# A change to a kernel

A Trainium2 kernel in raw Bass. Each change is traced through the code before it is run; then its result is given, and at the end why.

## The inputs

From the reference program:

~~~python
kernel_name = 'mk_cond_resid_d2_seqx_r4_e851e7'
~~~

The reference program's inputs, by name, type and shape:

~~~text
x: float32 [32, 256, 256]
cond_1024: float32 [32, 256]
L0_cond_router_W: float32 [512, 8]
L0_cond_router_bias: float32 [8]
L0_cond_w1: float32 [256, 512]
L0_cond_w3: float32 [256, 512]
L0_cond_w2: float32 [512, 256]
L0_cond_W1e: float32 [8, 256, 256]
L0_cond_W2e: float32 [8, 256, 256]
L1_cond_W: float32 [256, 512]
L1_cond_b: float32 [256]
L1_cond_alpha: float32 [256]
~~~

## The kernel

This version passes the check below. Parts that the changes do not touch are left out, as marked.

~~~python
from contextlib import ExitStack
import concourse.bass as bass
from concourse import mybir
F32 = mybir.dt.float32
F16 = mybir.dt.float16
I32 = mybir.dt.int32
ALU = mybir.AluOpType
ACT = mybir.ActivationFunctionType
AX_X = mybir.AxisListType.X
P = 128
TOPK = 2
N_SHARED = 1
EXPERT, SHARED = "expert", "shared"
NPAIR = 12
UNITS = [(EXPERT, p) for p in range(NPAIR)] + [(SHARED, m) for m in range(8)]
NU = len(UNITS)
NSH = NU - NPAIR
DOWN_LAG = 2
STEP_AT = {}
for _u in range(NU):
    for _half in (0, 1):
        if (_u, _half) not in ((8, 1), (0, 1), (2, 1), (4, 1), (7, 1), (10, 1), (12, 1), (19, 1)):
            STEP_AT[(_u, _half)] = len(STEP_AT)
TOKENS, TURN_X, OUT, LOGITS, RANKS, FIRST = "tokens", "turn_x", "out", "logits", "ranks", "first"
MISC = {2: (TURN_X, 0), 3: (TURN_X, 1), 4: (TURN_X, 2), 5: (TURN_X, 3), 6: (LOGITS, 0), 7: (OUT, 3), 8: (OUT, 0),
        9: (RANKS, 0), 12: (OUT, 1), 18: (OUT, 2)}
OWN_TURN = 5
SPARE = []
for _u in range(NU):
    if _u + 1 < OWN_TURN:
        SPARE.append((TOKENS, _u + 1, _u))
    if _u in MISC:
        SPARE.append(MISC[_u] + (_u,))
SPARE.append((FIRST, 0, NU - 1))
TAKEN = 3.0e38
PAD = -3.0e38
FAR = 8192.0
N_ROUTER_CONST = 8
N_CONST = 16
N_ROUTE_LINKS = 11
MASK_LINK = 5
N_PLACE_LINKS = 11
SLOT_LINK = 10
def moe_gated_recurrence(nc, x, cond, router_w, router_b, w1, w3, w2, w1e, w2e, gate_w, gate_b, alpha, out):
    NB, T, C = x.shape
    E, _, HE = w1e.shape
    HS = w1.shape[1]
    KC = C // P
    TT = P // NB
    NJ = 8
    TS = NJ * TT
    TG = TS // 2
    G = TG * NB
    NS = T // TS
    HALF = TG // 2
    STEP = KC * NB
    MID = HS // P
    NT = 2 * NPAIR
    assert KC == 2 and HE == 2 * P and MID == 4 and E == 8 and NS == 8 and len(STEP_AT) == TS
    assert (NJ * P * TOPK + E * (P - 1)) // P <= NT
    WUP = 64.0
    UP = 0.5 * WUP
    WDN = 64.0
    MEAN = 0.5 / ((N_SHARED + TOPK) * WDN)
    x_slots = [nc.dram_tensor(f"x_slots_{n}", [NT * P, C], F32).ap() for n in ("even", "odd")]
    y_slots = [nc.dram_tensor(f"y_slots_{n}", [NT * P, C], F32).ap() for n in ("even", "odd")]
    x_in = x.rearrange("b (g j t) c -> g t b j c", j=NJ, t=TT)
    out_v = out.rearrange("b (g q j t) c -> g q t b j c", q=4, j=2, t=TT)
    with ExitStack() as ctx:
        def sb(name, shape, dt=F32):
            return ctx.enter_context(nc.sbuf_tensor(name, shape, dt))
        def sem(name):
            return ctx.enter_context(nc.semaphore(name))
        bank = [ctx.enter_context(nc.psum_tensor(f"bank{i}", [P, 512], F32)) for i in range(8)]
        RING = 3
# ... lines 76 to 79 left out
        HL = ("high", "low")
# ... lines 81 to 93 left out
        gb = sb("gb", [2, C], F16)
        ones2 = sb("ones2", [2, HALF * NB], F16)
        al = sb("al", [P, KC])
        leak = sb("leak", [P, KC])
        ident = sb("ident", [P, P])
        below = sb("below", [P, P], F16)
        ones16 = sb("ones16", [P, P], F16)
        cond_in = sb("cond_in", [NB, C])
        cond_t = sb("cond_t", [P, KC, TT, NB])
        cond_lg = sb("cond_lg", [P, E])
        rbias = sb("rbias", [P, E])
# ... lines 105 to 133 left out
        tile_end = sb("tile_end", [P, E])
        tile_base = sb("tile_base", [P, E])
        past = sb("past", [P, NT, E])
        owner_f = sb("owner_f", [P, NT])
        owner_c = sb("owner_c", [P, NT])
        owner = sb("owner", [P, 2, NPAIR], I32)
        slot = sb("slot", [P, NJ, E])
        slot_up = sb("slot_up", [P, NJ, E])
        slot_dn = sb("slot_dn", [P, NJ, E])
        top_slot = sb("top_slot", [P, NJ])
        low_slot = sb("low_slot", [P, NJ])
        is_top = sb("is_top", [P, NJ, E])
        is_low = sb("is_low", [P, NJ, E])
        gate_top = sb("gate_top", [P, NJ, E])
        gate_low = sb("gate_low", [P, NJ, E])
        where = sb("where", [P, 2, NJ, TOPK], I32)
        gate2 = sb("gate2", [P, 2, NJ, TOPK])
        NIN = 3
        x_pair = sb("x_pair", [P, NIN, 2, C])
        xe = [sb(f"xe_{h}", [P, 2, KC, 2 * P], F16) for h in HL]
        act32 = sb("act32", [P, 2, 512])
        NR = 4
        hid = [sb(f"hid_{h}", [P, NR, 512], F16) for h in HL]
        NYS = 3
        y_pair = sb("y_pair", [P, NYS, 2 * C])
        NYG = 4
        y_got = sb("y_got", [P, NYG, TOPK, C])
        r_part = sb("r_part", [P, NYG, C])
        r_sum = sb("r_sum", [P, NYG, C])
        half32 = sb("half32", [P, G])
        prod32 = sb("prod32", [P, 2, G])
        zq = sb("zq", [P, 2, TS, KC, NB])
        zs = [sb(f"zs_{h}", [P, 2, TG, KC, NB], F16) for h in HL]
        hist = sb("hist", [P, TS, KC, NB])
        hs = [sb(f"hs_{h}", [P, 2, KC, NB], F16) for h in HL]
        th = sb("th", [P, 2, KC, NB])
        gz = sb("gz", [P, KC, NB])
        rest = sb("rest", [P, KC, NB])
        pre = sb("pre", [P, 2, KC, NB])
        o_ch = sb("o_ch", [P, KC, HALF, NB])
        o_tok = sb("o_tok", [P, 2, 2, C])
        NSTAGE = 4
        stage = zq[:].rearrange("p a t k b -> p (a t k b)").rearrange("p (n w) -> p n w", n=NSTAGE)
        s_x = [sem("s_x_even"), sem("s_x_odd")]
        s_rw = sem("s_rw")
        s_rbias = sem("s_rbias")
        s_small = sem("s_small")
        s_cond = sem("s_cond")
        s_gw = sem("s_gw")
        s_stage = [sem(f"s_stage{i}") for i in range(NSTAGE)]
        s_ident = sem("s_ident")
        s_zero0 = sem("s_zero0")
        s_zero = [sem("s_zero_even"), sem("s_zero_odd")]
        s_const = sem("s_const")
        s_convhi = sem("s_convhi")
        s_conv = sem("s_conv")
        s_turn0 = sem("s_turn0")
        s_gwhi = sem("s_gwhi")
        s_gwlo = sem("s_gwlo")
        s_condt = sem("s_condt")
        s_clg_ps = sem("s_clg_ps")
        s_xin = [sem(f"s_xin{i}") for i in range(NIN)]
        s_xt = sem("s_xt")
        s_xehi = sem("s_xehi")
        s_xelo = sem("s_xelo")
        s_up = sem("s_up")
        s_tanh = sem("s_tanh")
        s_su = sem("s_su")
        s_prod = sem("s_prod")
        s_hi = sem("s_hi")
        s_lo = sem("s_lo")
        s_down = sem("s_down")
        s_ev = sem("s_ev")
        s_yw = [sem(f"s_yw{i}") for i in range(NYS)]
        s_got = [sem(f"s_got{i}") for i in range(NYG)]
        s_rp = sem("s_rp")
        s_r = sem("s_r")
        s_y = sem("s_y")
        s_z = sem("s_z")
        s_zhi = sem("s_zhi")
        s_zlo = sem("s_zlo")
        s_step = sem("s_step")
        s_th = sem("s_th")
        s_rest = sem("s_rest")
        s_gz = sem("s_gz")
        s_pre = sem("s_pre")
        s_h = sem("s_h")
        s_hhi = sem("s_hhi")
        s_hlo = sem("s_hlo")
        s_turnx = sem("s_turnx")
        s_xhi = sem("s_xhi")
        s_xlo = sem("s_xlo")
        s_lgps = sem("s_lgps")
        s_lg = sem("s_lg")
        s_sg = sem("s_sg")
        s_route = sem("s_route")
        s_comb = sem("s_comb")
        s_rkps = sem("s_rkps")
        s_rk = sem("s_rk")
        s_chain = sem("s_chain")
        s_placed = sem("s_placed")
        s_scat = sem("s_scat")
        s_fence = sem("s_fence")
        s_och = sem("s_och")
        s_turno = sem("s_turno")
        s_otok = sem("s_otok")
        s_out = [sem(f"s_out{i}") for i in range(4)]
        class Body:
            def __init__(self, g, n, half=None):
                self.g, self.n = g, n
                self.half = n // 2 if half is None else half
                self.units = 0 <= n < NS
                self.tail = 1 <= n <= NS
                self.prep = n + 1 < NS
                self.late = 2 <= n <= NS + 1
            def there(self, what, part, n):
                if what == OUT:
                    return (1 <= n <= NS) if part < 3 else (2 <= n <= NS + 1)
                if what == TOKENS:
                    return 0 <= n < NS
                return 0 <= n + 1 < NS
# ... lines 255 to 278 left out
        USES = []
# ... lines 280 to 283 left out
        USES_TO = -(-len(USES) // RING) * RING
        n_sha = [sum(k == SHARED for k, _ in UNITS[:u + 1]) for u in range(NU)]
        def loads(b):
            return b.half + (1 if b.n % 2 == 0 else 2)
        def turn_bank(b, i):
            return spare if b.n >= 0 else (y_ps[0], y_ps[1], gate_ps[0], spare)[i]
        def pair_bank(p):
            return y_ps[p % 2] if p >= OWN_TURN else spare
        def ring_bank(what, u):
            return ring[USES.index((what, u)) % RING]
# ... lines 294 to 311 left out
        CONV = [("w1e", i) for i in range(0, E, 2)] + [("w2e", i) for i in range(0, E, 2)]
        N_EXPERT_CONV = len(CONV)
        CONV += [("w13", 0), ("w13", 1), ("w2", 0)]
        CONV_SLOT = [-1] * N_EXPERT_CONV + [5, 7, 9]
        def conv_parts(key):
            kind, i = key
            if kind in ("w1e", "w2e"):
                src = (w1e if kind == "w1e" else w2e)[i:i + 2].rearrange("e (k p) h -> p e k h", p=P)
                dst = [w[:, i:i + 2] for w in (w1e_s if kind == "w1e" else w2e_s)]
                return src, [d.rearrange("p e k h -> p (e k h)") for d in dst], 2, 2, 256
            if kind == "w13":
                src, dst = (w1, w3)[i].rearrange("(k p) h -> p k h", p=P), [w[:, i] for w in w13_s]
                return src, [d.rearrange("p k h -> p (k h)") for d in dst], 1, KC, HS
            src, dst = w2.rearrange("(k p) h -> p k h", p=P), [w[:, :, :] for w in w2_s]
            return src, [d.rearrange("p k h -> p (k h)") for d in dst], 1, MID, C
        def run_bodies(eng, body):
            for n in range(2):
                body(Body(n, n))
            with eng.Fori(1, NS // 2 - 1) as i:
                body(Body(i * 2, 2, i))
                body(Body(i * 2 + 1, 3, i))
            for n in range(NS - 2, NS + 2):
                body(Body(n, n))
        def bcast(ap):
            return ap[:].rearrange("p (j a) -> p j a", a=1).broadcast_to([P, NJ, E])
        def every_tile(ap):
            return ap[:].rearrange("p (a e) -> p a e", a=1).broadcast_to([P, NJ, E])
        def flat(ap):
            return ap.rearrange("p t k b -> p (t k b)")
        def flat3(ap):
            return ap.rearrange("p k b -> p (k b)")
        def gate_sums(s):
            at_col = (s % HALF) * STEP
            return gate_ps[(s // HALF) % 2][:, at_col:at_col + STEP]
        block = ctx.enter_context(nc.Block())
        @block.sync
        def _(sp):
            def load_x(g, par):
                for t in range(TT):
                    sp.dma_start(x_tok[NB * t:NB * (t + 1), par, :, :], x_in[g, t]).then_inc(s_x[par], 16)
            def load_weight(n):
                src, _, a, k, w = conv_parts(CONV[n])
                if n >= NSTAGE:
                    sp.wait_ge(s_conv, n - NSTAGE + 1)
                dst = stage[:, n % NSTAGE, 0:a * k * w]
                if a == 1:
                    sp.dma_start(dst.rearrange("p (k w) -> p k w", k=k), src).then_inc(s_stage[n % NSTAGE], 16)
                else:
                    sp.dma_start(dst.rearrange("p (a k w) -> p a k w", a=a, k=k), src
                                 ).then_inc(s_stage[n % NSTAGE], 16)
            def load_pair(par, p):
                sp.dma_start(x_pair[:, p % NIN], x_slots[par][2 * p * P:(2 * p + 2) * P, :].rearrange(
                    "(i p) c -> p i c", p=P)).then_inc(s_xin[p % NIN], 16)
            def next_section(b):
                sp.wait_ge(s_scat, (b.g + 2) * (16 * TOPK * NJ))
                for p in range(NIN):
                    if b.n >= 0:
                        sp.wait_ge(s_xt, b.g * NPAIR + NPAIR - NIN + p + 1)
                    load_pair((b.n + 1) % 2, p)
            def store(g, part):
                sp.wait_ge(s_otok, g * 4 + part + 1)
                for t in range(TT):
                    sp.dma_start(out_v[g, part, t], o_tok[NB * t:NB * (t + 1), part % 2, :, :]
                                 ).then_inc(s_out[part], 16)
            def body(b):
                for u in range(NU):
# ... lines 378 to 382 left out
                    if b.units and 0 <= u - DOWN_LAG < NPAIR:
                        p = u - DOWN_LAG
                        sp.wait_ge(s_ev, b.g * NPAIR + p + 1)
                        sp.dma_start(y_slots[b.n % 2][2 * p * P:(2 * p + 2) * P, :].rearrange("(i p) c -> p i c", p=P),
                                     y_pair[:, p % NYS].rearrange("p (i c) -> p i c", i=2)).then_inc(s_yw[p % NYS], 16)
                    if MISC.get(u, (None,))[0] == OUT and b.there(*MISC[u], b.n):
                        part = MISC[u][1]
                        store(b.g - (2 if part == 3 else 1), part)
# ... lines 391 to 393 left out
            for n in range(len(CONV)):
                if n == NSTAGE:
                    for k in range(KC):
                        sp.dma_start(al[:, k:k + 1], alpha.rearrange("(k p a) -> k p a", p=P, a=1)[k]
# ... lines 398 to 410 left out
        def _(pool):
# ... lines 412 to 423 left out
            def clear_slots(par):
                pool.dma_start(x_slots[par].rearrange("(a p i) c -> p a (i c)", p=P, i=2),
                               zeros[:].rearrange("p (a c) -> p a c", a=1).broadcast_to([P, NPAIR, 2 * C])
                               ).then_inc(s_zero[par], 16)
# ... lines 428 to 430 left out
            FENCES = 6
            SCAT_FIRST = 5
            def pass_fence(count):
                pool.wait_ge(s_fence, count)
                nc.gpsimd.tensor_tensor(fence_pool[:], zeros[:, 0:1], zeros[:, 1:2], ALU.mult).then_inc(s_fence, 1)
            def at_slots(dram, par, j, k):
                return bass.IndirectOffsetOnAxis(ap=where[:, par, j, k:k + 1], axis=0)
            def scatter(b):
                par = (b.n + 1) % 2
                pool.wait_ge(s_x[par], loads(b) * (16 * TT))
                pool.wait_ge(s_chain, (b.g + 1) * N_PLACE_LINKS + SLOT_LINK)
                if b.n == 0:
                    pool.wait_ge(s_zero[1], 16)
                pass_fence(b.g * FENCES + 1)
                scatter_tiles(par, range(0, SCAT_FIRST))
            def scatter_tiles(par, tiles):
                for j in tiles:
                    for k in range(TOPK):
                        pool.indirect_dma_start(x_slots[par], at_slots(x_slots, par, j, k), x_tok[:, par, j, :], None
                                                ).then_inc(s_scat, 16)
            def gather(b, j):
                par = b.n % 2
                for k in range(TOPK):
                    pool.indirect_dma_start(y_got[:, j % NYG, k, :], None, y_slots[par], at_slots(y_slots, par, j, k)
                                            ).then_inc(s_got[j % NYG], 16)
            def body(b):
                if b.prep:
# ... lines 458 to 460 left out
                if b.units:
# ... lines 462 to 465 left out
                    pass_fence(b.g * FENCES + 2)
                    for j in range(NYG):
                        gather(b, j)
                    if b.prep:
                        scatter_tiles((b.n + 1) % 2, range(SCAT_FIRST, NJ))
                    for j in range(NYG, NJ):
                        pool.wait_ge(s_r, b.g * NJ + j - NYG + 1)
                        pass_fence(b.g * FENCES + 3 + j - NYG)
                        gather(b, j)
            pool.wait_ge(s_zero[0], 16)
# ... lines 476 to 482 left out
        def _(act):
# ... lines 484 to 488 left out
            def act_turn_x(b, i):
                g, par = b.g + 1, (b.n + 1) % 2
                half, kc = i // KC, i % KC
                act.wait_ge(s_turnx, g * 4 + i + 1)
                if b.n >= 1:
                    act.wait_ge(s_z, (b.g * 2 - 1 + half) * KC)
                    act.wait_ge(s_up, b.g * NU)
                cols = slice(half * G, (half + 1) * G)
                src = turn_bank(b, i)
                nc.scalar.activation(xq[:, par, kc, cols], src[:], ACT.Copy, scale=0.5)
                nc.scalar.activation(xs[0][:, par, kc, cols], src[:], ACT.Copy, scale=0.5).then_inc(s_xhi, 1)
            def act_sigmoid(b):
                act.wait_ge(s_lg, b.g + 2)
                if b.n >= 0:
                    act.wait_ge(s_comb, b.g + 1)
                nc.scalar.activation(sg[:], lg[:], ACT.Sigmoid).then_inc(s_sg, 1)
                nc.scalar.preload_act_table(ACT.Gelu)
            def act_out(b, part):
                g = b.g - (2 if part == 3 else 1)
                n = b.n - (2 if part == 3 else 1)
                act.wait_ge(s_turno, g * 4 + part + 1)
                if part >= 2:
                    act.wait_ge(s_out[part - 2], (g + 1) * (16 * TT))
                elif n >= 1:
                    act.wait_ge(s_out[part + 2], g * (16 * TT))
                nc.scalar.activation(o_tok[:, part % 2].rearrange("p j c -> p (j c)"),
                                     spare[:], ACT.Copy).then_inc(s_otok, 1)
            def pair_high(b, p, ahead=0):
                g, n = b.g + ahead, b.n + ahead
                act.wait_ge(s_xt, g * NPAIR + p + 1)
                if p >= 2:
                    act.wait_ge(s_up, g * NU + p - 1)
                elif n > 0:
                    act.wait_ge(s_up, g * NU - NU + NPAIR - 2 + p + 1)
                nc.scalar.activation(xe[0][:, p % 2].rearrange("p k s -> p (k s)"), pair_bank(p)[:], ACT.Copy, scale=0.5
                                     ).then_inc(s_xehi, 1)
            def hid_free(b, u):
                if b.n > 0 or u >= NR:
                    act.wait_ge(s_down, b.g * NU + u - NR + 1)
            def gelu(b, u):
                act.wait_ge(s_up, b.g * NU + u + 1)
                if u >= 2:
                    act.wait_ge(s_lo, b.g * NU + u - 1)
                elif b.n > 0:
                    act.wait_ge(s_lo, b.g * NU - NU + NPAIR - 2 + u + 1)
                src = ring_bank("up", u)
                nc.scalar.activation(act32[:, u % 2], src[:], ACT.Gelu, scale=1.0 / UP)
                hid_free(b, u)
                nc.scalar.activation(hid[0][:, u % NR], src[:], ACT.Gelu, scale=1.0 / UP).then_inc(s_hi, 1)
            def result(b, p):
                act.wait_ge(s_down, b.g * NU + p + 1)
                if p >= NYS or b.n > 0:
                    act.wait_ge(s_yw[p % NYS], b.g * (16 * NPAIR // NYS) + p // NYS * 16)
                nc.scalar.activation(y_pair[:, p % NYS], ring_bank("down", p)[:], ACT.Copy).then_inc(s_ev, 1)
            def tanh(b, u):
                act.wait_ge(s_up, b.g * NU + u + 1)
                n = n_sha[u] - 1
                if b.n > 0 or n >= 1:
                    act.wait_ge(s_su, b.g * NSH + n)
                nc.scalar.activation(half32[:], ring_bank("first", u)[:], ACT.Tanh, scale=0.5 / UP
                                     ).then_inc(s_tanh, 1)
            def shared_high(b, back, u):
                g = b.g - back
                act.wait_ge(s_prod, g * NSH + n_sha[u])
                act.wait_ge(s_down, g * NU + u - NR + 1)
                nc.scalar.activation(hid[0][:, u % NR], prod32[:, n_sha[u] % 2], ACT.Copy).then_inc(s_hi, 1)
            def act_z(b, back, half):
                g = b.g - back
                act.wait_ge(s_z, (g * 2 + half + 1) * KC)
                nc.scalar.activation(flat(zs[0][:, half]), flat(zq[:, (b.n - back) % 2, half * TG:(half + 1) * TG]),
                                     ACT.Copy).then_inc(s_zhi, 1)
            def act_gate(b, s):
                r = b.g - 1
                act.wait_ge(s_step, r * TS + s + 1)
                nc.scalar.activation(flat3(th[:, s % 2]), gate_sums(s), ACT.Tanh, scale=0.5 / UP
                                     ).then_inc(s_th, 1)
            def act_h(b, s):
                r = b.g - 1
                act.wait_ge(s_pre, r * TS + s + 1)
                if b.n > 1 and s % HALF == 0:
                    act.wait_ge(s_och, r * 4 - 4 + s // HALF + 1)
                src = flat3(pre[:, s % 2])
                nc.scalar.activation(flat3(hs[0][:, s % 2]), src, ACT.Tanh).then_inc(s_hhi, 1)
                nc.scalar.activation(flat3(hist[:, s]), src, ACT.Tanh).then_inc(s_h, 1)
            def misc(b, u):
                if u in MISC and b.there(*MISC[u], b.n):
                    what, part = MISC[u]
                    if what == TURN_X:
                        act_turn_x(b, part)
                    elif what == OUT:
                        act_out(b, part)
            def body(b):
                for u, (kind, _) in enumerate(UNITS):
                    if u == 0 and b.tail:
                        shared_high(b, 1, NU - 1)
                    if b.units and u + 1 < NPAIR:
                        pair_high(b, u + 1)
                    if b.units and kind == EXPERT:
                        gelu(b, u)
                    for half in (0, 1):
                        s = STEP_AT.get((u, half)) if b.tail else None
                        if s is not None:
                            act_gate(b, s)
                        if half == 0 and b.units and u > NPAIR:
                            shared_high(b, 0, u - 1)
                        if s is not None:
                            act_h(b, s)
                        if half == 0:
                            if b.units and kind == SHARED:
# ... lines 598 to 614 left out
            def conv(n):
                _, dst, a, k, w = conv_parts(CONV[n])
                act.wait_ge(s_stage[n % NSTAGE], 16 * (n // NSTAGE + 1))
                nc.scalar.activation(dst[0], stage[:, n % NSTAGE, 0:a * k * w], ACT.Copy, scale=WUP
                                     ).then_inc(s_convhi, 1)
            def recurrence_setup():
                for i in range(2):
                    act.wait_ge(s_turn0, i + 1)
                    nc.scalar.activation(flat3(gwt[0][:, KC * i:KC * i + KC]), gate_ps[i][:], ACT.Copy,
                                         scale=(UP, WUP)[i]).then_inc(s_gwhi, 1)
                nc.scalar.activation(hs[0][:, 1], cond_t[:, :, 0, :], ACT.Copy).then_inc(s_hhi, 1)
                nc.scalar.activation(hist[:, TS - 1], cond_t[:, :, 0, :], ACT.Copy).then_inc(s_h, 1)
            act.wait_ge(s_condt, 1)
            prologue = Body(-1, -1)
# ... lines 629 to 636 left out
        def _(dve):
            done = [0]
            def link(ins):
                done[0] += 1
                ins.then_inc(s_const, 1)
                dve.wait_ge(s_const, done[0])
            def low_x(b, i):
                g, par = b.g + 1, (b.n + 1) % 2
                half, kc = i // KC, i % KC
                cols = slice(half * G, (half + 1) * G)
                dve.wait_ge(s_xhi, g * 4 + i + 1)
                dve.tensor_tensor(xs[1][:, par, kc, cols], xq[:, par, kc, cols], xs[0][:, par, kc, cols],
                                  ALU.subtract).then_inc(s_xlo, 1)
            def logits(b):
                g = b.g + 1
                dve.wait_ge(s_lgps, g + 1)
                if b.n >= 0:
                    dve.wait_ge(s_sg, g)
                dve.scalar_tensor_tensor(lg[:], spare[:, 0:NJ * E].rearrange("p (j e) -> p j e", e=E), 1.0 / UP,
                                         every_tile(cond_lg), ALU.mult, ALU.add).then_inc(s_lg, 1)
            def chain(s, g, steps, first, last):
                for n in range(first, last + 1):
                    if n > 0:
                        dve.wait_ge(s, g * (len(steps) - 1) + n)
                    for i in steps[n]:
                        ins = i()
                    if n < len(steps) - 1:
                        ins.then_inc(s, 1)
                return ins
            each = range(NJ)
            tt, ts = dve.tensor_tensor, dve.tensor_scalar
            ROUTE = [
                [lambda: tt(sel[:, :, 0:E], sg[:], every_tile(rbias), ALU.add)],
                [lambda: dve.memset(fence[:], 0.0)] + [lambda j=j: dve.max(top8[:, j], sel[:, j, 0:E]) for j in each],
                [lambda: dve.tensor_copy(seek[:, :, 0:TOPK], top8[:, :, 0:TOPK])],
# ... lines 672 to 675 left out
                [lambda: tt(smask[:], mask[:], sg[:], ALU.mult)],
                [lambda: dve.tensor_reduce(den[:], smask[:], AX_X, ALU.add)],
                [lambda: ts(deps[:], den[:], 1e-9, None, ALU.add),
                 lambda: ts(okay[:], den[:], 1e-9, None, ALU.is_gt)],
                [lambda: dve.reciprocal(drec[:], deps[:]),
                 lambda: ts(alt[:], okay[:], -1.0 / TOPK, 1.0 / TOPK, ALU.mult, ALU.add)],
                [lambda: tt(part_b[:], mask[:], bcast(alt), ALU.mult),
                 lambda: tt(okrec[:], drec[:], okay[:], ALU.mult)],
                [lambda: tt(part_a[:], smask[:], bcast(okrec), ALU.mult)],
                [lambda: tt(comb[:], part_a[:], part_b[:], ALU.add)],
            ]
            def route(b, first, last):
                g = b.g + 1
                if first == 0:
                    dve.wait_ge(s_sg, g + 1)
                    if b.n >= 0:
                        dve.wait_ge(s_rkps, g)
                assert len(ROUTE) == N_ROUTE_LINKS + 1
                ins = chain(s_route, g, ROUTE, first, last)
                if last == len(ROUTE) - 1:
                    ins.then_inc(s_comb, 1)
            def place_steps(par):
                counts = ranks[:, NJ * E:].rearrange("p (e a) -> p e a", a=1).broadcast_to([P, E, 8])
                rank = ranks[:, 0:NJ * E].rearrange("p (j e) -> p j e", e=E)
                owner_pair = owner_c[:].rearrange("p (n i) -> p n i", i=2)
                over = lambda ap: ap.rearrange("p (a e) -> p a e", a=1).broadcast_to([P, NT, E])
                return [
                    [lambda: tt(opened[:], counts, full_at[:].rearrange("p (a k) -> p a k", a=1).broadcast_to([P, E, 8]),
                                ALU.is_gt)],
                    [lambda: dve.tensor_reduce(scan[0][:, E:], opened[:], AX_X, ALU.add)],
                    [lambda: tt(scan[1][:, E:], scan[0][:, E:], scan[0][:, E - 1:2 * E - 1], ALU.add)],
                    [lambda: tt(scan[2][:, E:], scan[1][:, E:], scan[1][:, E - 2:2 * E - 2], ALU.add)],
                    [lambda: tt(tile_end[:], scan[2][:, E:], scan[2][:, E - 4:2 * E - 4], ALU.add)],
                    [lambda: tt(past[:], tile_no[:].rearrange("p (i a) -> p i a", a=1).broadcast_to([P, NT, E]),
                                over(tile_end[:]), ALU.is_ge),
                     lambda: tt(tile_base[:], tile_end[:], scan[0][:, E:], ALU.subtract)],
                    [lambda: dve.tensor_reduce(owner_f[:], past[:], AX_X, ALU.add),
                     lambda: dve.scalar_tensor_tensor(slot[:], every_tile(tile_base), float(P), rank, ALU.mult, ALU.add)],
                    [lambda: ts(owner_c[:], owner_f[:], float(E - 1), None, ALU.min),
                     lambda: dve.scalar_tensor_tensor(slot_up[:], slot[:], 1.0, mask[:], ALU.add, ALU.mult),
                     lambda: dve.scalar_tensor_tensor(slot_dn[:], slot[:], FAR, mask[:], ALU.subtract, ALU.mult)],
                    [lambda: dve.scalar_tensor_tensor(owner[:, par], owner_pair[:, :, 1], float(E), owner_pair[:, :, 0],
                                                      ALU.mult, ALU.add),
                     lambda: dve.tensor_reduce(top_slot[:], slot_up[:], AX_X, ALU.max),
                     lambda: dve.tensor_reduce(low_slot[:], slot_dn[:], AX_X, ALU.min)],
                    [lambda: ts(where[:, par, :, 1], top_slot[:], 1.0, None, ALU.subtract),
                     lambda: ts(where[:, par, :, 0], low_slot[:], FAR, None, ALU.add),
                     lambda: tt(is_top[:], slot_up[:], bcast(top_slot), ALU.is_equal),
                     lambda: tt(is_low[:], slot_dn[:], bcast(low_slot), ALU.is_equal)],
                    [lambda: tt(gate_top[:], is_top[:], comb[:], ALU.mult),
                     lambda: tt(gate_low[:], is_low[:], comb[:], ALU.mult)],
                    [lambda: dve.tensor_reduce(gate2[:, par, :, 1], gate_top[:], AX_X, ALU.add),
                     lambda: dve.tensor_reduce(gate2[:, par, :, 0], gate_low[:], AX_X, ALU.add)],
                ]
            N_PLACE = N_PLACE_LINKS + 1
            def place(b, first, last):
                g = b.g + 1
                if first == 0:
                    dve.wait_ge(s_rkps, g + 1)
                    dve.tensor_copy(ranks[:], spare[:, 0:NJ * E + E]).then_inc(s_rk, 1)
                    dve.wait_ge(s_rk, g + 1)
                    dve.wait_ge(s_comb, g + 1)
                ins = chain(s_chain, g, place_steps((b.n + 1) % 2), first, last)
                if last == N_PLACE - 1:
                    ins.then_inc(s_placed, 1)
            def pair_low(b, p, ahead=0):
                g = b.g + ahead
                dve.wait_ge(s_xehi, g * NPAIR + p + 1)
                dve.scalar_tensor_tensor(xe[1][:, p % 2].rearrange("p k s -> p (k s)"), pair_bank(p)[:], 0.5,
                                         xe[0][:, p % 2].rearrange("p k s -> p (k s)"), ALU.mult, ALU.subtract
                                         ).then_inc(s_xelo, 1)
            def product(b, u):
# ... lines 748 to 750 left out
                elif b.n > 0:
                    dve.wait_ge(s_lo, b.g * NU - 2 + n + 1)
                dve.wait_ge(s_tanh, b.g * NSH + n + 1)
                buf = prod32[:, (n + 1) % 2]
                dve.scalar_tensor_tensor(buf, half32[:], 1.0, ring_bank("first", u)[:], ALU.add, ALU.mult
                                         ).then_inc(s_su, 1)
                dve.wait_ge(s_su, b.g * NSH + n + 1)
                dve.scalar_tensor_tensor(buf, buf, 0.5 / (UP * UP), ring_bank("second", u)[:], ALU.mult, ALU.mult
                                         ).then_inc(s_prod, 1)
            def low(b, back, u):
                g = b.g - back
                dve.wait_ge(s_hi, g * NU + u + 1)
                if b.n - back > 0 or u >= NR:
                    dve.wait_ge(s_down, g * NU + u - NR + 1)
                full = act32[:, u % 2] if u < NPAIR else prod32[:, n_sha[u] % 2]
                dve.tensor_tensor(hid[1][:, u % NR], full, hid[0][:, u % NR], ALU.subtract).then_inc(s_lo, 1)
            GATED_AT = {(0, 15, 0): (0, 0), (0, 15, 1): (0, 1), (0, 16, 0): (0, 2), (0, 16, 1): (0, 3),
                        (1, 0, 0): (1, 1), (1, 0, 1): (1, 2), (1, 1, 0): (1, 3)}
            def gated(b, back, half, i):
                g = b.g - back
                n = b.n - back
                j = half * NYG + i
                if i == 0 and half == 0:
                    dve.wait_ge(s_placed, g + 1)
                if i == 0 and (n > 0 or half > 0):
                    dve.wait_ge(s_y, g * 2 + half)
                dve.wait_ge(s_got[i], (g * 2 + half + 1) * (16 * TOPK))
                dve.tensor_scalar(r_part[:, i], y_got[:, i, 0], gate2[:, n % 2, j, 0:1], None, ALU.mult
                                  ).then_inc(s_rp, 1)
                dve.wait_ge(s_rp, g * NJ + j + 1)
                dve.scalar_tensor_tensor(r_sum[:, i], y_got[:, i, 1], gate2[:, n % 2, j, 1:2], r_part[:, i],
                                         ALU.mult, ALU.add).then_inc(s_r, 1)
            def residual(b, back, half):
                g, par = b.g - back, (b.n - back) % 2
                dve.wait_ge(s_y, g * 2 + half + 1)
                for kc in range(KC):
                    dve.scalar_tensor_tensor(zq[:, par, half * TG:(half + 1) * TG, kc, :],
                                             y_ps[kc][:].rearrange("p (t b) -> p t b", b=NB), MEAN,
                                             xq[:, par, kc, half * G:(half + 1) * G].rearrange("p (t b) -> p t b", b=NB),
                                             ALU.mult, ALU.add).then_inc(s_z, 1)
            def low_z(b, back, half):
                g, par = b.g - back, (b.n - back) % 2
                dve.wait_ge(s_zhi, g * 2 + half + 1)
                dve.tensor_tensor(flat(zs[1][:, half]), flat(zq[:, par, half * TG:(half + 1) * TG]),
                                  flat(zs[0][:, half]), ALU.subtract).then_inc(s_zlo, 1)
            def rec_rest(b, s):
                r = b.g - 1
                for kc in range(KC):
                    last = dve.scalar_tensor_tensor(rest[:, kc], hist[:, (s - 1) % TS, kc], leak[:, kc:kc + 1],
                                                    zq[:, (b.n - 1) % 2, s, kc], ALU.mult, ALU.add)
                last.then_inc(s_rest, 1)
            def rec_pre(b, s):
                r = b.g - 1
                if s == 0:
                    rec_rest(b, 0)
                dve.wait_ge(s_rest, r * TS + s + 1)
                dve.wait_ge(s_th, r * TS + s + 1)
                dve.tensor_tensor(flat3(gz[:]), flat3(th[:, s % 2]), flat3(zq[:, (b.n - 1) % 2, s]), ALU.mult
                                  ).then_inc(s_gz, 1)
                dve.wait_ge(s_gz, r * TS + s + 1)
                dve.tensor_tensor(flat3(pre[:, s % 2]), flat3(gz[:]), flat3(rest[:]), ALU.add).then_inc(s_pre, 1)
            def rec_low(b, s):
                r = b.g - 1
                dve.wait_ge(s_h, r * TS + s + 2)
                dve.tensor_tensor(flat3(hs[1][:, s % 2]), flat3(hist[:, s]), flat3(hs[0][:, s % 2]),
                                  ALU.subtract).then_inc(s_hlo, 1)
                if s + 1 < TS:
                    rec_rest(b, s + 1)
            def out_channels(b, part):
                back = 2 if part == 3 else 1
                g, par = b.g - back, (b.n - back) % 2
                if part > 0 or b.n > 1:
                    dve.wait_ge(s_turno, g * 4 + part)
                dve.wait_ge(s_h, g * TS + (part + 1) * HALF + 1)
                quarter = slice(part * HALF, (part + 1) * HALF)
                for kc in range(KC):
                    ins = dve.scalar_tensor_tensor(o_ch[:, kc], zq[:, par, quarter, kc, :], 2.0,
                                                   hist[:, quarter, kc, :], ALU.mult, ALU.add)
                ins.then_inc(s_och, 1)
            def body(b):
                for u, (kind, _) in enumerate(UNITS):
                    if u == 0 and b.tail:
                        low(b, 1, NU - 1)
                        gated(b, 1, 1, 0)
                    if b.units and u + 1 < NPAIR:
                        pair_low(b, u + 1)
                    if u == 18 and b.units:
                        residual(b, 0, 0)
                    for half in (0, 1):
                        s = STEP_AT.get((u, half)) if b.tail else None
                        if s is not None:
                            rec_pre(b, s)
                        if half == 0 and b.units:
                            if kind == EXPERT:
                                low(b, 0, u)
                            elif u > NPAIR:
                                low(b, 0, u - 1)
                        if s is not None:
                            rec_low(b, s)
                        if half == 0:
# ... lines 851 to 873 left out
                            logits(b)
                        if u == 7:
                            route(b, 0, 5)
                        if u == 9:
                            place(b, 0, 3)
                        if u == 10:
                            place(b, 8, N_PLACE - 1)
                    if b.units:
                        if u == 18:
                            low_z(b, 0, 0)
                    for n in range(len(CONV)):
                        if b.n == 0 and CONV_SLOT[n] == u:
                            conv(n)
                    if b.n == 0 and u == 14:
                        constants()
                    if b.n == 0 and u == 16:
                        recurrence_setup()
                if b.prep:
                    pair_low(b, 0, 1)
            def conv(n):
                _, dst, a, k, w = conv_parts(CONV[n])
                dve.wait_ge(s_convhi, n + 1)
                dve.scalar_tensor_tensor(dst[1], stage[:, n % NSTAGE, 0:a * k * w], WUP, dst[0],
                                         ALU.mult, ALU.subtract).then_inc(s_conv, 1)
            def constants():
                dve.wait_ge(s_small, 16 * 3)
                link(dve.memset(ones2[:], 1.0))
                link(dve.tensor_scalar(leak[:], al[:], -1.0, 1.0, ALU.mult, ALU.add))
                link(dve.tensor_scalar(gb_full[:], gb_in[:], UP, None, ALU.mult))
                link(dve.tensor_copy(gb_hi[:], gb_full[:]))
                link(dve.tensor_tensor(gb_lo[:], gb_full[:], gb_hi[:], ALU.subtract))
                link(dve.tensor_scalar(gb_lo2[:], gb_lo[:], ident[0:2, 1:2], None, ALU.mult))
                link(dve.scalar_tensor_tensor(gb[:], gb_hi[:], ident[0:2, 0:1], gb_lo2[:], ALU.mult, ALU.add))
                assert done[0] == N_CONST
            def recurrence_setup():
                for i in range(2):
                    dve.wait_ge(s_gwhi, i + 1)
                    dve.scalar_tensor_tensor(flat3(gwt[1][:, KC * i:KC * i + KC]), gate_ps[i][:], (UP, WUP)[i],
                                             flat3(gwt[0][:, KC * i:KC * i + KC]), ALU.mult, ALU.subtract
                                             ).then_inc(s_gwlo, 1)
                dve.wait_ge(s_h, 1)
                dve.tensor_tensor(flat3(hs[1][:, 1]), flat3(hist[:, TS - 1]), flat3(hs[0][:, 1]),
                                  ALU.subtract).then_inc(s_hlo, 1)
            link(dve.memset(sel[:], PAD))
            link(dve.memset(seek[:], PAD))
            for part in scan:
                link(dve.memset(part[:, 0:E], 0.0))
            link(dve.memset(ones16[:], 1.0))
            dve.wait_ge(s_clg_ps, 1)
            for t in range(TT):
                ins = dve.tensor_copy(cond_t[:, :, t, :], bank[0][:, 0:STEP].rearrange("p (k b) -> p k b", k=KC))
            ins.then_inc(s_condt, 1)
            dve.wait_ge(s_rw, 16)
            link(dve.tensor_scalar(rwx[0][:], rw[:, 0:KC, :], WUP, None, ALU.mult))
            link(dve.scalar_tensor_tensor(rwx[1][:], rw[:, 0:KC, :], WUP, rwx[0][:], ALU.mult, ALU.subtract))
            assert done[0] == N_ROUTER_CONST
            prologue = Body(-1, -1)
            for i in range(4):
                low_x(prologue, i)
            dve.wait_ge(s_clg_ps, 2)
            link(dve.tensor_copy(cond_lg[:], bank[1][:, 0:E]))
            logits(prologue)
            dve.wait_ge(s_rbias, 16)
# ... lines 937 to 944 left out
        def _(pe):
            def mm(out_ap, w, mov, start, stop):
                return pe.matmul(out_ap, w, mov, start=start, stop=stop, skip_group_check=True)
            def pairs(out_ap, w, mov, start, stop, chunks):
                last, n = None, len(chunks) * 3
                for i, k in enumerate(chunks):
                    for j, (a, c) in enumerate(((0, 0), (1, 0), (0, 1))):
                        last = mm(out_ap, w(a, k), mov(c, k), start and i == 0 and j == 0, stop and i * 3 + j == n - 1)
                return last
            experts = {}
            def load_experts(b, p):
                both = pe.value_load(owner[0:1, b.n % 2, p:p + 1], min_val=0, max_val=E * E - 1)
                experts[p % 4, 0], experts[p % 4, 1] = both % E, both // E
# ... lines 958 to 971 left out
            def down_expert(b, u):
                pe.wait_ge(s_lo, b.g * NU + u + 1)
                ring_free(pe, b, "down", u)
                dst = ring_bank("down", u)
                for i in range(2):
                    v = experts[u % 4, i]
                    last = pairs(dst[:, i * C:(i + 1) * C],
                                 lambda a, h: hid[a][:, u % NR, (h * 2 + i) * P:(h * 2 + i + 1) * P],
                                 lambda c, h: w2e_s[c][:, v, h, :], True, True, range(KC))
                last.then_inc(s_down, 1)
            def up_shared(b, u):
                half, m = divmod(UNITS[u][1], MID)
                if u == NPAIR:
                    pe.wait_ge(s_xlo, b.g * 4 + 4)
                    if b.n == 0:
                        pe.wait_ge(s_conv, len(CONV))
                for i, what in enumerate(("first", "second")):
                    ring_free(pe, b, what, u)
                    last = pairs(ring_bank(what, u)[:], lambda a, k: w13_s[a][:, i, k, m * P:(m + 1) * P],
                                 lambda c, k: xs[c][:, b.n % 2, k, half * G:(half + 1) * G], True, True, range(KC))
                last.then_inc(s_up, 1)
            def down_shared(b, back, u):
                half, m = divmod(UNITS[u][1], MID)
                g = b.g - back
                pe.wait_ge(s_lo, g * NU + u + 1)
                if m == 0 and half == 0:
                    pe.wait_ge(s_xelo, g * NPAIR + NPAIR)
                elif m == 0:
                    pe.wait_ge(s_z, (g * 2 + half) * KC)
                for kc in range(KC):
                    last = pairs(y_ps[kc][:], lambda a, k: w2_s[a][:, m, kc * P:(kc + 1) * P],
                                 lambda c, k: hid[c][:, u % NR], m == 0, False, [0])
                last.then_inc(s_down, 1)
            def add_routed(b, back, half):
                g = b.g - back
                for j in range(NYG):
                    pe.wait_ge(s_r, g * NJ + half * NYG + j + 1)
                    for kc in range(KC):
                        last = mm(y_ps[kc][:, j * P:(j + 1) * P], r_sum[:, j, kc * P:(kc + 1) * P], ident[:],
                                  False, j == NYG - 1)
                last.then_inc(s_y, 1)
            def gate_fill(b, back, half, hf):
                g = b.g - back
                n = b.n - back
                if n == 0 and half == 0 and hf == 0:
                    pe.wait_ge(s_gwlo, 2)
                    pe.wait_ge(s_const, N_CONST)
                pe.wait_ge(s_zlo, g * 2 + half + 1)
                if n > 0 or half > 0:
                    pe.wait_ge(s_th, (g * 2 + half) * TG - (0 if hf else HALF))
                for jc in range(KC):
                    cols = slice(jc * P, (jc + 1) * P)
                    dst = gate_ps[hf][:].rearrange("p (t k b) -> p t k b", k=KC, b=NB)[:, :, jc, :]
                    mm(dst, gb[:, cols], ones2[:].rearrange("p (t b) -> p t b", b=NB), jc == 0, False)
                    pairs(dst, lambda a, k: gwt[a][:, KC + k, cols],
                          lambda c, k: zs[c][:, half, hf * HALF:(hf + 1) * HALF, k, :], False, False, range(KC))
            def gate_step(b, s):
                r = b.g - 1
                for c, weights, ready in ((0, (0, 1), s_hhi), (1, (0,), s_hlo)):
                    pe.wait_ge(ready, r * TS + s + 1)
                    for jc in range(KC):
                        for a in weights:
                            for k in range(KC):
                                last = mm(gate_sums(s)[:, jc * NB:(jc + 1) * NB], gwt[a][:, k, jc * P:(jc + 1) * P],
                                          hs[c][:, (s - 1) % 2, k, :], False, False)
                last.then_inc(s_step, 1)
# ... lines 1038 to 1051 left out
            def misc(b, u):
                if u not in MISC or not b.there(*MISC[u], b.n):
                    return
                what, part = MISC[u]
                if b.n >= 0 or what != TURN_X:
                    released(pe, b, SPARE.index((what, part, u)))
                g, par = b.g + 1, (b.n + 1) % 2
                if what == TURN_X:
                    half, k = divmod(part, KC)
                    if part == 0:
                        pe.wait_ge(s_x[par], loads(b) * (16 * TT))
                    for j in range(NJ // 2):
                        last = pe.transpose(turn_bank(b, part)[:, j * P:(j + 1) * P],
                                            x_tok[:, par, half * (NJ // 2) + j, k * P:(k + 1) * P], ident[:])
                    last.then_inc(s_turnx, 1)
                elif what == LOGITS:
                    pe.wait_ge(s_xlo, g * 4 + 4)
                    for j in range(NJ):
                        last = pairs(spare[:, j * E:(j + 1) * E],
                                     lambda a, k: xs[a][:, par, k, j * P:(j + 1) * P],
                                     lambda c, k: rwx[c][:, k, :], True, True, range(KC))
                    last.then_inc(s_lgps, 1)
                elif what == RANKS:
                    pe.wait_ge(s_route, (b.g + 1) * N_ROUTE_LINKS + MASK_LINK)
                    chosen = mask16[:].rearrange("p j e -> p (j e)")
                    mm(spare[:, 0:NJ * E], below[:], chosen, True, False)
                    for d in range(1, NJ):
                        mm(spare[:, d * E:NJ * E], ones16[:], chosen[:, 0:(NJ - d) * E], False, False)
                    for j in range(NJ):
                        last = mm(spare[:, NJ * E:NJ * E + E], ones16[:], mask16[:, j, :], False, j == NJ - 1)
                    last.then_inc(s_rkps, 1)
                else:
                    g = b.g - (2 if part == 3 else 1)
                    pe.wait_ge(s_och, g * 4 + part + 1)
                    for j in range(2):
                        for kc in range(KC):
                            last = pe.transpose(spare[:, j * C + kc * P:j * C + (kc + 1) * P],
                                                o_ch[:, kc, j * TT:(j + 1) * TT, :].rearrange("p t b -> p (t b)"),
                                                ident[:])
                    last.then_inc(s_turno, 1)
# ... lines 1092 to 1129 left out
            def recurrence_setup():
                pe.wait_ge(s_gw, 16)
                for i in range(2):
                    for k in range(KC):
                        for jc in range(KC):
                            c0 = (i * KC + k) * P
                            last = pe.transpose(gate_ps[i][:, k * C + jc * P:k * C + (jc + 1) * P],
                                                gw[:, jc, c0:c0 + P], ident[:])
                    last.then_inc(s_turn0, 1)
# ... lines 1139 to 1158 left out
_INS = ['x', 'cond_1024', 'L0_cond_router_W', 'L0_cond_router_bias', 'L0_cond_w1', 'L0_cond_w3', 'L0_cond_w2',
        'L0_cond_W1e', 'L0_cond_W2e', 'L1_cond_W', 'L1_cond_b', 'L1_cond_alpha']
_OUTS = [((32, 256, 256), 'float32')]
def kernel(**inputs):
# ... lines 1163 to 1168 left out
    for name in _INS:
        a = _np.ascontiguousarray(inputs[name])
        arrays[f"in_{name}_dram"] = a
        args.append(nc.dram_tensor(f"in_{name}_dram", a.shape, _mybir.dt.from_np(a.dtype), kind="ExternalInput").ap())
    for i, (shape, dtype) in enumerate(_OUTS):
        dt = _mybir.dt.from_np(_np.dtype(dtype))
        args.append(nc.dram_tensor(f"out_{i}_dram", shape, dt, kind="ExternalOutput").ap())
# ... lines 1176 to 1180 left out
~~~

## The check

Each version is built for the chip and then run in the instruction-level simulator with its race detector on. The run must end, and the outputs must be finite and agree with the reference within bounds. A version can fail by a data race, a semaphore race, a deadlock, NaN or inf, wrong values, a read of memory that it has not written, or a refusal by the build. The simulator fills memory that was never written with NaN and refuses most reads of bytes that still belong to an earlier tile. The race detector takes semaphore waits and drains, with what follows from them, as order. Queue order serves between TensorE's matmuls and transposes, except in the row-tile case below; on another engine it does not order a compute instruction's write after an earlier compute instruction's read, whatever the distance. It also counts as data races, when nothing orders them, two engines on one PSUM bank and 32-partition quadrant, reads included; two matmuls from different row tiles of one tiling mode into one bank and quadrant; and two Pool instructions in which different Q7 cores both read or both write the same 16 partitions, the cores being counted from each operand's start partition. A wait on an engine's compute instruction covers its earlier compute instructions. Most reads of SBUF or PSUM bytes last written under another tensor's name are refused, padding included.

## Change 1, to the kernel above

~~~diff
--- before.py
+++ after.py
@@ -36,7 +36,7 @@
 PAD = -3.0e38
 FAR = 8192.0
 N_ROUTER_CONST = 8
-N_CONST = 16
+N_CONST = 17
 N_ROUTE_LINKS = 11
 MASK_LINK = 5
 N_PLACE_LINKS = 11
@@ -158,18 +158,17 @@
         y_pair = sb("y_pair", [P, NYS, 2 * C])
         NYG = 4
         y_got = sb("y_got", [P, NYG, TOPK, C])
-        r_part = sb("r_part", [P, NYG, C])
+        r_part = sb("r_part", [P, 2, C])
         r_sum = sb("r_sum", [P, NYG, C])
         half32 = sb("half32", [P, G])
         prod32 = sb("prod32", [P, 2, G])
         zq = sb("zq", [P, 2, TS, KC, NB])
+        zr = sb("zr", [P, 2, KC, NB, 2])
         zs = [sb(f"zs_{h}", [P, 2, TG, KC, NB], F16) for h in HL]
         hist = sb("hist", [P, TS, KC, NB])
         hs = [sb(f"hs_{h}", [P, 2, KC, NB], F16) for h in HL]
-        th = sb("th", [P, 2, KC, NB])
-        gz = sb("gz", [P, KC, NB])
-        rest = sb("rest", [P, KC, NB])
-        pre = sb("pre", [P, 2, KC, NB])
+        th = sb("th", [P, 2, KC, NB, 2])
+        pre = sb("pre", [P, 2, KC, NB, 2])
         o_ch = sb("o_ch", [P, KC, HALF, NB])
         o_tok = sb("o_tok", [P, 2, 2, C])
         NSTAGE = 4
@@ -215,7 +214,6 @@
         s_step = sem("s_step")
         s_th = sem("s_th")
         s_rest = sem("s_rest")
-        s_gz = sem("s_gz")
         s_pre = sem("s_pre")
         s_h = sem("s_h")
         s_hhi = sem("s_hhi")
@@ -560,14 +558,14 @@
             def act_gate(b, s):
                 r = b.g - 1
                 act.wait_ge(s_step, r * TS + s + 1)
-                nc.scalar.activation(flat3(th[:, s % 2]), gate_sums(s), ACT.Tanh, scale=0.5 / UP
+                nc.scalar.activation(flat3(th[:, s % 2, :, :, 1]), gate_sums(s), ACT.Tanh, scale=0.5 / UP
                                      ).then_inc(s_th, 1)
             def act_h(b, s):
                 r = b.g - 1
                 act.wait_ge(s_pre, r * TS + s + 1)
                 if b.n > 1 and s % HALF == 0:
                     act.wait_ge(s_och, r * 4 - 4 + s // HALF + 1)
-                src = flat3(pre[:, s % 2])
+                src = flat3(pre[:, s % 2, :, :, 1])
                 nc.scalar.activation(flat3(hs[0][:, s % 2]), src, ACT.Tanh).then_inc(s_hhi, 1)
                 nc.scalar.activation(flat3(hist[:, s]), src, ACT.Tanh).then_inc(s_h, 1)
             def misc(b, u):
@@ -775,10 +773,10 @@
                 if i == 0 and (n > 0 or half > 0):
                     dve.wait_ge(s_y, g * 2 + half)
                 dve.wait_ge(s_got[i], (g * 2 + half + 1) * (16 * TOPK))
-                dve.tensor_scalar(r_part[:, i], y_got[:, i, 0], gate2[:, n % 2, j, 0:1], None, ALU.mult
+                dve.tensor_scalar(r_part[:, i % 2], y_got[:, i, 0], gate2[:, n % 2, j, 0:1], None, ALU.mult
                                   ).then_inc(s_rp, 1)
                 dve.wait_ge(s_rp, g * NJ + j + 1)
-                dve.scalar_tensor_tensor(r_sum[:, i], y_got[:, i, 1], gate2[:, n % 2, j, 1:2], r_part[:, i],
+                dve.scalar_tensor_tensor(r_sum[:, i], y_got[:, i, 1], gate2[:, n % 2, j, 1:2], r_part[:, i % 2],
                                          ALU.mult, ALU.add).then_inc(s_r, 1)
             def residual(b, back, half):
                 g, par = b.g - back, (b.n - back) % 2
@@ -795,8 +793,9 @@
                                   flat(zs[0][:, half]), ALU.subtract).then_inc(s_zlo, 1)
             def rec_rest(b, s):
                 r = b.g - 1
+                dve.tensor_copy(flat3(zr[:, s % 2, :, :, 0]), flat3(zq[:, (b.n - 1) % 2, s]))
                 for kc in range(KC):
-                    last = dve.scalar_tensor_tensor(rest[:, kc], hist[:, (s - 1) % TS, kc], leak[:, kc:kc + 1],
+                    last = dve.scalar_tensor_tensor(zr[:, s % 2, kc, :, 1], hist[:, (s - 1) % TS, kc], leak[:, kc:kc + 1],
                                                     zq[:, (b.n - 1) % 2, s, kc], ALU.mult, ALU.add)
                 last.then_inc(s_rest, 1)
             def rec_pre(b, s):
@@ -805,10 +804,9 @@
                     rec_rest(b, 0)
                 dve.wait_ge(s_rest, r * TS + s + 1)
                 dve.wait_ge(s_th, r * TS + s + 1)
-                dve.tensor_tensor(flat3(gz[:]), flat3(th[:, s % 2]), flat3(zq[:, (b.n - 1) % 2, s]), ALU.mult
-                                  ).then_inc(s_gz, 1)
-                dve.wait_ge(s_gz, r * TS + s + 1)
-                dve.tensor_tensor(flat3(pre[:, s % 2]), flat3(gz[:]), flat3(rest[:]), ALU.add).then_inc(s_pre, 1)
+                every = lambda ap: ap.rearrange("p k b i -> p (k b i)")
+                dve.tensor_tensor_scan(every(pre[:, s % 2]), every(th[:, s % 2]), every(zr[:, s % 2]), 0.0,
+                                       ALU.mult, ALU.add).then_inc(s_pre, 1)
             def rec_low(b, s):
                 r = b.g - 1
                 dve.wait_ge(s_h, r * TS + s + 2)
@@ -898,6 +896,7 @@
             def constants():
                 dve.wait_ge(s_small, 16 * 3)
                 link(dve.memset(ones2[:], 1.0))
+                link(dve.memset(th[:], 0.0))
                 link(dve.tensor_scalar(leak[:], al[:], -1.0, 1.0, ALU.mult, ALU.add))
                 link(dve.tensor_scalar(gb_full[:], gb_in[:], UP, None, ALU.mult))
                 link(dve.tensor_copy(gb_hi[:], gb_full[:]))
~~~

### Trace

1. The diff, hunk by hunk.
 - `N_CONST` goes from 16 to 17.
 - `r_part` shrinks from NYG=4 slots to 2.
 - `zr` is new, [P,2,KC,NB,2]. `th` and `pre` gain a trailing axis of 2. `gz` and `rest` go.
 - Semaphore `s_gz` goes.
 - `act_gate` writes `th[:, s % 2, :, :, 1]`, and `act_h` reads `pre[:, s % 2, :, :, 1]`.
 - `gated` uses `r_part[:, i % 2]`.
 - `rec_rest` adds a copy of zq into `zr[..., 0]` and writes its two results into `zr[..., 1]`.
 - `rec_pre` replaces two tensor_tensor instructions by one `tensor_tensor_scan`.
 - `constants` gains `link(dve.memset(th[:], 0.0))`.

2. The count. Links before `constants()`: sel, seek, three `scan` parts (`scan[0]` to `scan[2]` are used) and ones16 make 6. The two rwx links make 8, which meets `assert done[0] == N_ROUTER_CONST`. `cond_lg` makes 9. `constants()` had seven links, to 16, and now has eight, to 17. The assert `done[0] == N_CONST` holds. The printed wait `pe.wait_ge(s_const, N_CONST)` follows the constant, so it still means all links.

3. Space per partition. r_part loses 2 x 256 x 4 = 2048 bytes. zr adds 2 x 2 x 32 x 2 x 4 = 1024. th and pre add 512 each. gz and rest give back 256 each. The net is 512 bytes fewer, and one semaphore fewer.

4. `r_part` with two slots. Does `gated(i)` overwrite a slot still being read by the scalar_tensor_tensor of `i-2`? Queue order on VectorE does not serve here. Take half 0. i=0 writes slot 0, waits for s_rp, then STT0 reads slot 0. i=1 writes slot 1, then `dve.wait_ge(s_rp, g * NJ + j + 1)` waits for the tensor_scalar of i=1. That instruction was issued after STT0, and a wait on an engine's compute instruction covers its earlier compute instructions, so STT0 is finished. Then STT1 is issued, and i=2 writes slot 0: ordered. The write of i=3 into slot 1 comes after the s_rp wait of i=2, which covers STT1.
 Across halves, i=0 of half 1 (j=4) reuses slot 0, last read by STT2. The s_rp wait of i=3 covers STT2. i=1 of half 1 reuses slot 1, and the wait inside i=0 covers STT3. The next body starts again at slot 0 after j=6 and j=7, which is the same pattern. `GATED_AT` keeps i ascending, with `gated(b, 1, 1, 0)` at u=0 ahead of (1,0,0). Every reuse is two calls back, and the intervening s_rp wait closes it.

5. Arithmetic of the scan. Along the flattened `(k b i)` axis, the state is th*state + zr. At i=0, th is 0 and zr is zq, so the state becomes 0*previous + zq = zq. At i=1, th is tanh and zr is rest, so the state is tanh*zq + rest. That is the old gz + rest, and it lands in `pre[..., 1]`, which `act_h` reads. The initial 0.0 is multiplied by 0 at the first element. Previous states are finite, so 0*previous is 0. All 128 elements of `pre` are written.

6. Views and legality. `th[:, s % 2, :, :, 1]` has k stride 64 and b stride 2. Since 32*2 = 64, `(k b)` merges to 64 elements of stride 2. `every` views are contiguous, 128 elements. All scan operands are SBUF fp32 beginning at partition 0, so the page on VectorE's rule about two SBUF inputs in different quadrants is met. The rest STTs write [P,32] with step 2, and their inputs are [P,32].

7. Who writes the zeros in `th[..., 0]`, and is the memset ordered against ScalarE? `constants()` runs in body 0 at u=14. `act_gate` exists only where `b.tail`, from n=1. Its `act.wait_ge(s_step, ...)` follows `gate_step`, which waits on s_hlo. The first s_hlo increment comes from `recurrence_setup` at u=16 on VectorE, after the link wait on the memset. So the ScalarE write to index 1 is after the memset, and nothing rewrites index 0. The scan's read of the zeros follows `dve.wait_ge(s_const, done[0])`.

8. `th` slot reuse. `act_gate(s)` writes slot s%2, read last by scan(s-2). It waits for gate_step(s), which waits on s_hhi at r*TS+s+1, from `act_h(s-1)`, which waits for s_pre of s-1. That covers scan(s-1) and scan(s-2). At s=0 of the next body, s_hhi from step 31 plays the same part.

9. `zr` reuse and reads. `rec_rest(s+1)` follows `dve.wait_ge(s_h, r * TS + s + 2)`, whose producer `act_h(s)` waited for scan(s). Scan(s-1), the last reader of slot (s+1)%2, is therefore finished. For s=0, the s_h wait in `rec_low(31)` of the previous body covers scan(31) and scan(30). In the first tail body nothing was read earlier. For the read side, `last.then_inc(s_rest, 1)` is on the second STT, and its wait covers the copy and the first STT.

10. Is the copy's interleaved write beside the STT a race? The copy touches index 0 and the STTs index 1, disjoint bytes. `place_steps` writes `where[:, par, :, 1]` and `where[:, par, :, 0]` back to back in the same interleaved form, in one link without a wait, so exact byte footprints are already relied upon.

11. The copy's read of zq. It sits directly before the STTs that read the same `zq[(b.n - 1) % 2, s]` columns, with no wait between, so its producer order is the order of those reads. For s=0, `low_z(b, 0, 0)` waits on s_zhi, whose `act_z` waits for s_z from `residual`. For half 1 the placement is in the partly omitted `body`, but the STT at the same point needs the same data. Later overwrites of zq come after the s_rest wait, which covers the copy, where s_gz formerly covered the read.

12. `pre` reuse. Scan(s) writes the slot read by `act_h(s-2)`. Both activations are covered by s_h, on the second, which VectorE awaited in `rec_low(s-2)`.

13. Removed s_gz: its only printed wait and increment were both in `rec_pre`, and both went. `rest` and `gz` have no other printed use.

14. Weighing. No count, operand or order was found broken. The riskiest new access is the two-slot `r_part` overwrite, closed by the intervening `dve.wait_ge(s_rp, g * NJ + j + 1)`. The next is the ScalarE write into the zeroed `th`, closed by the s_hlo wait in `gate_step`. The forecast is that the version passes.

Verdict before the run: it passes the check (chance of passing: 90 in 100).

### Result

The version passed the check.

## Why change 1 passed

A near version was refused by the build:

~~~text
AssertionError: ran out of SBUF while allocating tensor hist (dt.float32[128, 32, 2, 32]); need 8192B, have 416B (base=228928, top=229344)
  line 1174, in kernel: moe_gated_recurrence(nc, *args)
  line 168, in moe_gated_recurrence: hist = sb("hist", [P, TS, KC, NB])
  line 71, in sb: return ctx.enter_context(nc.sbuf_tensor(name, shape, dt))
~~~

From that version to this one (the hunks that bear on the fault; 2 others are left out):

~~~diff
--- before.py
+++ after.py
@@ -159,10 +159,10 @@
         NYG = 4
         y_got = sb("y_got", [P, NYG, TOPK, C])
-        r_part = sb("r_part", [P, NYG, C])
+        r_part = sb("r_part", [P, 2, C])
         r_sum = sb("r_sum", [P, NYG, C])
         half32 = sb("half32", [P, G])
         prod32 = sb("prod32", [P, 2, G])
-        zr = sb("zr", [P, 2, TS, KC, NB, 2])
-        zq, rest = zr[:, :, :, :, :, 0], zr[:, :, :, :, :, 1]
+        zq = sb("zq", [P, 2, TS, KC, NB])
+        zr = sb("zr", [P, 2, KC, NB, 2])
         zs = [sb(f"zs_{h}", [P, 2, TG, KC, NB], F16) for h in HL]
         hist = sb("hist", [P, TS, KC, NB])
@@ -774,8 +774,8 @@
                     dve.wait_ge(s_y, g * 2 + half)
                 dve.wait_ge(s_got[i], (g * 2 + half + 1) * (16 * TOPK))
-                dve.tensor_scalar(r_part[:, i], y_got[:, i, 0], gate2[:, n % 2, j, 0:1], None, ALU.mult
+                dve.tensor_scalar(r_part[:, i % 2], y_got[:, i, 0], gate2[:, n % 2, j, 0:1], None, ALU.mult
                                   ).then_inc(s_rp, 1)
                 dve.wait_ge(s_rp, g * NJ + j + 1)
-                dve.scalar_tensor_tensor(r_sum[:, i], y_got[:, i, 1], gate2[:, n % 2, j, 1:2], r_part[:, i],
+                dve.scalar_tensor_tensor(r_sum[:, i], y_got[:, i, 1], gate2[:, n % 2, j, 1:2], r_part[:, i % 2],
                                          ALU.mult, ALU.add).then_inc(s_r, 1)
             def residual(b, back, half):
@@ -794,6 +794,7 @@
             def rec_rest(b, s):
                 r = b.g - 1
+                dve.tensor_copy(flat3(zr[:, s % 2, :, :, 0]), flat3(zq[:, (b.n - 1) % 2, s]))
                 for kc in range(KC):
-                    last = dve.scalar_tensor_tensor(rest[:, (b.n - 1) % 2, s, kc], hist[:, (s - 1) % TS, kc], leak[:, kc:kc + 1],
+                    last = dve.scalar_tensor_tensor(zr[:, s % 2, kc, :, 1], hist[:, (s - 1) % TS, kc], leak[:, kc:kc + 1],
                                                     zq[:, (b.n - 1) % 2, s, kc], ALU.mult, ALU.add)
                 last.then_inc(s_rest, 1)
~~~

The tightest point is space. The near version held `zr` for all steps, 2 x 32 x 2 x 32 x 2 x 4 = 32768 bytes per partition, with `zq` and `rest` as views of it. The build stopped at `hist`: "need 8192B, have 416B". That message decides the refusal.

Here `zq = sb("zq", [P, 2, TS, KC, NB])` takes 16384 and the two-slot `zr` 1024, which frees 15360. That alone clears `hist` with 416 + 15360 - 8192 = 7584 left. The printed tensors after it (`hs` 512, `th` 1024, `pre` 1024, `o_ch` 2048, `o_tok` 4096) need 8704. The cut of `r_part` from 4096 to 2048 bytes supplies the rest: 9632 against 8704, so 928 remain.

Both savings reuse slots. `r_part[:, i % 2]` is safe because `dve.wait_ge(s_rp, g * NJ + j + 1)` of call i-1 covers the scalar_tensor_tensor of call i-2, by the check's rule that a wait on an engine's compute instruction covers its earlier compute instructions. A two-slot `zr` is safe because `dve.wait_ge(s_h, r * TS + s + 2)` precedes `rec_rest(b, s + 1)`, and `act_h` had waited on s_pre from the scan. Versions without those waits were not run.

On a chip. No chip run of this version is shown, and a pass in the simulator leaves that open.

The trace in hindsight. The forecast was right. Step 3 decided whether it fits: the net of 512 bytes fewer is correct on recount (2048 freed by `r_part` and 512 by `gz` and `rest`; 1024 added by `zr` and 1024 by `th` and `pre`). It did not note that without the `r_part` cut the change would add 1536 bytes. Step 4 closed the hazard which that cut opens, and steps 8, 9 and 12 closed the other slot reuses. Step 11 rested partly on the left-out part of `body` for half 1 of `zq`; step 10 leaned on the interleaved writes in `place_steps`. The pass settles both doubts for the simulator only.

To carry over. When a recurrence's operands are interleaved for a scan, add up the bytes of the tensors allocated after the grown one too, and where a buffer is cut to two slots to make room, find the wait between a slot's last read and its next write.
